# A change to a kernel

A Trainium2 kernel in raw Bass. Each change is traced through the code before it is run; then its result is given, and at the end why.

## The inputs

From the reference program:

~~~python
kernel_name = 'mk_flamingo_gated_d1_seqx_r4_a57a69'
~~~

The reference program's inputs, by name, type and shape:

~~~text
x: float32 [1, 2048, 256]
ctx_1024: float32 [1, 1601, 256]
mask_1x1xSxS2_bk0: bool [1, 1, 2048, 1601]
g_xattn: float32 [1]
g_ffn: float32 [1]
L0_xattn_Wq: float32 [256, 1024]
L0_xattn_Wk: float32 [256, 1024]
L0_xattn_Wv: float32 [256, 1024]
L0_xattn_Wo: float32 [1024, 256]
L0_ffn_Wg: float32 [8, 256]
L0_ffn_W1: float32 [8, 512, 256]
L0_ffn_W2: float32 [8, 512, 256]
L0_ffn_W3: float32 [8, 256, 512]
~~~

## The kernel

This version passes the check below. Parts that the changes do not touch are left out, as marked.

~~~python
from contextlib import ExitStack
import concourse.bass as bass
from concourse import mybir
F32 = mybir.dt.float32
BF16 = mybir.dt.bfloat16
I32 = mybir.dt.int32
U8 = mybir.dt.uint8
ALU = mybir.AluOpType
ACT = mybir.ActivationFunctionType
AX = mybir.AxisListType
P = 128
S = 2048
SK = 1601
D = 256
H = 16
HD = 64
KT = D // P
NT = S // P
HP = H // 2
GT = 4
GQ = GT * P
NR = NT // GT
CHUNKS = NR * HP
DUOS = CHUNKS * GT
NB = 4
BK = 400
LASTK = SK - (NB - 1) * BK
LAST0 = (NB - 1) * BK
# ... lines 29 to 31 left out
SKP = LAST0 + LASTP
VW = HD + 1
# ... lines 34 to 36 left out
TAIL = LASTK - (NS - 1) * P
RING_P = 8
MASKED = float(2.0 ** 125)
EPS = 1e-5
NE = 8
FH = 512
HT = FH // P
# ... lines 44 to 49 left out
RSQRT_BITS = float(0x5f3759df)
# ... lines 51 to 55 left out
MASK_DMAS = 4
MT = NT // MASK_DMAS
ROUTE0 = HP * GT + 15
LAST_STAGE = 29
BESIDE = ((0, 1, 2, 3), (4, 5, 6, 7), (8, 9, 10), (12, 13, 14), (15, 16), (17, 18, 19, 20, 21), (22, 23), (24, 25), (26, 27), (28, 29))
# ... lines 61 to 68 stand in the diff
LAST_WO = DUOS + 10
STEPS_FAST = DUOS + 12
def block_of(b):
    last = b == NB - 1
    return b * BK, LASTK if last else BK, STRIP if last else BK // NS
def build(nc, x, ctxT, mask, g_xattn, g_ffn, Wq, Wk, Wv, Wo, WgT, W1T, W2T, W3T, out):
    with ExitStack() as ctx:
# ... lines 76 to 79 left out
        def sem(name):
            return ctx.enter_context(nc.semaphore(name))
        xs = sb("xs", [P, NT, D], F32)
        ident = sb("ident", [P, P], F32)
        ones = sb("ones", [P, P], F32)
        before = sb("before", [P, P], F32)
# ... lines 86 to 90 left out
        word_max = sb("word_max", [P, 2, NT], F32)
        rowflag = sb("rowflag", [P, 4], F32)
        plainflag = sb("plainflag", [1, 1], I32)
# ... lines 94 to 108 left out
        both = sb("both", [P, 2 * GT, NE], F32)
# ... lines 110 to 133 left out
        with ExitStack() as attn:
            xnT = sb("xnT", [P, KT, S], F32, attn)
            wq_sb = sb("wq_sb", [P, KT, H * HD], F32, attn)
            with ExitStack() as fast:
                biases = sb("biases", [P, NT, LASTK], BF16, fast)
                kT = sb("kT", [P, HP, LASTK], F32, fast)
                qT = sb("qT", [P, 2, GQ], F32, fast)
                v_sb = sb("v_sb", [P, NS, H, HD], F32, fast)
# ... lines 142 to 147 left out
                with ExitStack() as filling:
                    wv_sb = sb("wv_sb", [P, KT, H * HD], F32, filling)
# ... lines 150 to 153 left out
                wk_sb = sb("wk_sb", [P, KT, H * HD], F32, fast)
                xn = sb("xn", [P, GT, D], F32, fast)
            with ExitStack() as slow:
                g_ctxT = sb("g_ctxT", [P, KT, SKP], F32, slow)
                g_v = sb("g_v", [STRIP, NB * NS, H, VW], F32, slow)
                g_wv = sb("g_wv", [P, KT, H * HD], F32, slow)
                o_rows = sb("o_rows", [P, H * HD], F32, slow)
                g_oT = sb("g_oT", [P, HP, P], F32, slow)
                g_wk = sb("g_wk", [P, KT, H * HD], F32, slow)
# ... lines 163 to 181 left out
            yg = sb("yg", [P, 3, D], F32, ffn)
        ps_s = [psum(f"ps_s{n}") for n in range(4)]
        ps_t = [psum("ps_t0"), psum("ps_t1")]
        ps_o = psum("ps_o")
# ... lines 186 to 195 stand in the diff
        tanh_ready = sem("tanh_ready")
        flag_step, flag_sum, flag_ready = sem("flag_step"), sem("flag_sum"), sem("flag_ready")
        xnT_ps, xnT_ready = sem("xnT_ps"), sem("xnT_ready")
        q_ps, q_ready = sem("q_ps"), sem("q_ready")
        k_ps, k_ready = sem("k_ps"), sem("k_ready")
# ... lines 201 to 245 left out
        def write_pads(eng, e0, e1):
            eng.wait_ge(pads_made, 2)
            eng.wait_ge(pad_rows_ready, 1)
            for e in range(e0, e1):
                row = eng.value_load(pad_row[0:1, e:e + 1], min_val=0, max_val=(NE - 1) * REGION + S)
                eng.dma_start(x_regrouped[bass.ds(row, P), :], pads[:, :]).then_inc(padded, 16)
        def load_expert(eng, e):
            for n, w, k in ((0, W1T, KT), (1, W2T, KT), (2, W3T, HT)):
                eng.dma_start(w_sb[:, e, n * KT * FH:(n + 1) * KT * FH].rearrange("p (k n) -> p k n", k=k),
                              w[e].rearrange("(k p) n -> p k n", p=P)).then_inc(expert_in[e], 16)
        def tiles_there(eng):
            eng.wait_ge(sched_ready, 7)
            return eng.value_load(n_tiles[0:1, 0:1], min_val=FULL, max_val=NG)
        def last_tile(eng):
            return eng.value_load(n_tiles[0:1, 1:2], min_val=FULL - 1, max_val=NG - 1)
        def table(eng, row, s, top_value):
            return eng.value_load(sched[0:1, row, bass.ds(s, 1)], min_val=0, max_val=top_value)
        def scores_bank(u):
            return ps_s[u % 4] if u < 2 * BURST else (ps_s + ps_t)[(u - 2 * BURST) % 5]
# ... lines 265 to 281 stand in the diff
            eng.wait_ge(probs_ready, 2 * PRE)
            eng.wait_ge(inv_ready, PRE - 1)
            eng.wait_ge(scaled, PRE - 1)
            eng.wait_ge(blocks_ready, PRE - 2)
        def q_bank(c):
            return ps_a if c < QUERIES_T else ps_t[1]
        def wo_bank(g, half):
            return ps_s[2 + half] if g == CHUNKS // 2 - 1 else ps_a
        def half_bank(r, half):
            return ps_s[2] if isinstance(r, int) and r == NR - 1 and half == 1 else ps_a
        def last_block_only(eng):
            eng.wait_ge(flag_ready, 1)
            return eng.value_load(plainflag[0:1, 0:1], min_val=0, max_val=1) == 1
# ... lines 295 to 298 left out
        def counts_bank(r):
            return ps_o if isinstance(r, int) and r == NR - 2 else ps_a
        def turned_banks(d):
            return ((ps_s[3], ps_t[1]), (ps_t[0], ps_s[0]), (ps_s[1], ps_s[2]), (ps_s[3], ps_t[1]))[d - LAST_DUO]
        def pv_bank(c):
            return ps_s[0] if c == CHUNKS - 1 else ps_o
        def regroup(eng, c, g, b):
            strips = len(range(g, BLOCKS, 4))
            eng.dma_start(probsT[32 * g:32 * g + 32, c % 2, 0:strips, b, :, :],
# ... lines 308 to 312 left out
        CONSTS = 10
        @block.sync
        def _(sp):
# ... lines 316 to 340 stand in the diff
            sp.dma_start(wg_sb[:, :, :], WgT.rearrange("(k p) e -> p k e", p=P)).then_inc(wg_in, 16)
            def store(g):
                sp.wait_ge(group_added, g + 1)
# ... lines 344 to 379 left out
            with sp.If(last_block_only(sp)):
                sp.wait_ge(pads_set, 2)
                for c in range(CHUNKS - 1):
# ... lines 383 to 385 left out
                    for g in range(4):
                        for b in range(2 if c == CHUNKS - 2 else 3):
# ... lines 388 to 390 left out
                sp.wait_ge(probsT_in[0], 16 * REGROUP * CHUNKS // 2)
                sp.wait_ge(probsT_in[1], 16 * REGROUP * (CHUNKS // 2 - 1))
                sp.wait_ge(q_ready, CHUNKS)
# ... lines 394 to 408 left out
                sp.wait_ge(pv_ready, CHUNKS)
# ... lines 410 to 415 left out
            with sp.Else():
                settled(sp)
                sp.dma_start(g_wk[:, :, :], Wk.rearrange("(k p) n -> p k n", p=P)).then_inc(g_w_in, 16)
# ... lines 419 to 438 left out
            for s in range(FULL, NG):
                sp.wait_ge(xg_in[s % RING], 16 * 5 * (s // RING + 1))
                with sp.If(there > s):
# ... lines 442 to 450 stand in the diff
            pool.memset(v_sb[:, NS - 1, :, :], 0.0).then_inc(pads_ready, 1)
# ... lines 452 to 458 stand in the diff
            pool.affine_select(out=before[:, :], in_=before[:, :], compare_op=ALU.is_gt, fill=0.0, base=0,
                               pattern=[[1, P]], channel_multiplier=-1).then_inc(const_ready, 1)
            for tile, base, step, n in ((rank, NE, -1, NE), (number, 0, 1, NE), (fill, 0, P, NT), (turn, 0, 1, NSCHED)):
                pool.iota(tile[:, :], pattern=[[step, n]], base=base, channel_multiplier=0,
                          allow_small_or_imprecise_dtypes=True).then_inc(const_ready, 1)
            pool.iota(row_no[:, :], pattern=[[P, NT + 1]], base=0, channel_multiplier=1,
                      allow_small_or_imprecise_dtypes=True).then_inc(const_ready, 1)
            def mask_biases(c):
                pool.wait_ge(mask_in[c], 16)
                pool.tensor_scalar(biases[:, c * MT:(c + 1) * MT, :], mask8[:, c * MT:(c + 1) * MT, LAST0:SK],
                                   -MASKED, MASKED, ALU.mult, ALU.add).then_inc(biases_ready, 1)
            pool.wait_ge(pads_made, 1)
            pool.wait_ge(const_ready, CONSTS)
            pool.tensor_copy(pads[:, ID_COL:], row_no[:, NT:]).then_inc(pads_made, 1)
            pool.tensor_scalar(taken[:, :], number[:, :], float(REGION), None, ALU.mult).then_inc(pads_made, 1)
# ... lines 474 to 517 left out
            def scale(d):
                pool.wait_ge(inv_ready, d + 1)
                u = 2 * d % RING_P
                duo = probs[:, u:u + 2, 0:LASTK]
                pool.tensor_tensor(duo, duo, inv_sum[:, u:u + 2].unsqueeze(2).to_broadcast([P, 2, LASTK]), ALU.mult)\
                    .then_inc(scaled, 1)
            def step_of(n):
# ... lines 525 to 531 stand in the diff
                if 1 <= n <= DUOS:
                    scale(n - 1)
                r, s = group_of(n)
                if r is not None:
                    routing(r, s)
            for n in range(PRE):
                step_of(n)
            def fast_attention():
                for n in range(PRE, STEPS_FAST):
                    step_of(n)
                pool.wait_ge(scaled, DUOS)
            def full_attention():
                settled(pool)
                pool.memset(g_ctxT[:, :, SK:], 0.0).then_inc(g_pads, 1)
                pool.memset(g_v[:, :, :, HD:], 1.0).then_inc(g_pads, 1)
# ... lines 547 to 590 left out
        @block.scalar
        def _(act):
            def gates_tanh():
                act.wait_ge(g_in, 32)
# ... lines 595 to 601 stand in the diff
            def move_xnT(c):
                act.wait_ge(xnT_ps, c + 1)
                act.copy(xnT[:, c % 2, c // 2 * GQ:(c // 2 + 1) * GQ], ps_t[c % 2][:, :]).then_inc(xnT_ready, 1)
# ... lines 605 to 611 stand in the diff
                               accum_out=word_max[:, 0, c:c + 1]).then_inc(words_seen, 1)
            def routing(r, s):
                if s in (9, 10):
                    half = s - 9
# ... lines 616 to 627 left out
            def exps(d):
                for u in (2 * d, 2 * d + 1):
                    b = u % RING_P
                    act.wait_ge(masked_ready, u + 1)
                    act.activation(probs[:, b, 0:LASTK], probs[:, b, 0:LASTK], ACT.Exp, bias=neg_max[:, b:b + 1],
                                   scale=-1.0, accum_out=sum_exp[:, b:b + 1]).then_inc(probs_ready, 1)
            def values(c):
# ... lines 635 to 638 left out
                act.copy(v_sb[0:w, s, 8 * half:8 * half + 8, :],
                         ps_o[0:w, :].rearrange("p (h d) -> p h d", h=8)).then_inc(v_ready, 1)
# ... lines 641 to 646 left out
            def move_turned(d):
                act.wait_ge(turned_ps, d - LAST_DUO + 1)
                bank, c, t = turned_banks(d)[1], CHUNKS - 1, d % GT
# ... lines 650 to 653 left out
            def step_of(n):
                if n == PRE:
# ... lines 656 to 658 left out
                if n - 1 in K_STEPS:
                    keys(K_STEPS[n - 1])
# ... lines 661 to 665 left out
                if n % 4 == 1 and 0 <= n // 4 - 3 < CHUNKS:
# ... lines 667 to 670 left out
                r, s = group_of(n)
                if r is not None:
                    routing(r, s)
                if n < DUOS:
# ... lines 675 to 698 stand in the diff
                for n in range(PRE, STEPS_FAST):
                    step_of(n)
                act.wait_ge(probs_ready, 2 * DUOS)
                act.wait_ge(oT_ready, CHUNKS)
            def full_attention():
# ... lines 704 to 710 left out
                for c in range(2 * NB * NS):
                    act.wait_ge(g_v_ps, c + 1)
                    half, w = c % 2, block_of(c // 2 // NS)[2]
                    act.copy(g_v[0:w, c // 2, 8 * half:8 * half + 8, 0:HD],
                             ps_s[half][0:w, :].rearrange("p (h d) -> p h d", h=8)).then_inc(g_v_ready, 1)
                with act.Fori(0, NT) as i:
# ... lines 717 to 720 left out
                    with act.Fori(0, HP) as pair:
                        n = HP * i + pair
                        for b in range(NB):
                            act.wait_ge(g_k_ps, NB * n + b + 1)
                            act.mul(g_k[:, 0:block_of(b)[1]], ps_a[:, 0:block_of(b)[1]], -1.0).then_inc(g_k_ready, 1)
# ... lines 726 to 729 left out
                        for odd in range(2):
                            for b in range(NB):
                                w = block_of(b)[2]
                                act.wait_ge(g_probsT_ps, 2 * NB * n + NB * odd + b + 1)
                                act.copy(g_probsT[0:w, :], ps_t[0][0:w, :]).then_inc(g_probsT_ready, 1)
                    for half in range(2):
                        act.wait_ge(g_oT_ps, 2 * i + half + 1)
                        act.copy(g_oT[:, 4 * half:4 * half + 4, :],
                                 [ps_t[1], ps_a][half][:, :].rearrange("p (c n) -> p c n", c=4)).then_inc(g_oT_ready, 1)
# ... lines 739 to 743 left out
            def experts():
                def silu_of(s):
# ... lines 746 to 748 left out
                    act.activation(silu[:, :], ps_s[0][:, :], ACT.Silu).then_inc(silu_ready, 1)
                def copy_gatedT(s):
# ... lines 751 to 753 left out
                    act.copy(gatedT[:, :, :], ps_t[0][:, :].rearrange("p (k n) -> p k n", k=HT)).then_inc(gatedT_ready, 1)
# ... lines 755 to 781 left out
        def _(dve):
            def rsqrt(n, inv, t, a, values, counter, done):
                if n > 0:
                    dve.wait_ge(counter, done + n)
# ... lines 786 to 800 left out
            def mean_and_rsqrt(t0, t1, done):
# ... lines 802 to 805 left out
                for n in range(11):
                    rsqrt(n, stat[:, 0, t0:t1], stat[:, 1, t0:t1], stat[:, 2, t0:t1], mean_var[:, t0:t1, 1], ln, done)
                dve.wait_ge(ln, done + 11)
# ... lines 809 to 811 left out
                   .then_inc(xn_ready, 1)
            def mask_words(c):
                dve.wait_ge(mask_in[c], 16)
# ... lines 815 to 820 stand in the diff
                normalise(t)
# ... lines 822 to 828 stand in the diff
                dve.tensor_scalar(rowflag[:, 2:3], rowflag[:, 0:1], 0.0, None, ALU.is_equal).then_inc(flag_step, 1)
                dve.tensor_scalar(rowflag[:, 3:4], rowflag[:, 1:2], 0.0, None, ALU.is_gt).then_inc(flag_step, 1)
                dve.wait_ge(flag_step, 4)
# ... lines 832 to 838 stand in the diff
                ranks = rank[:, :].unsqueeze(1).to_broadcast([P, GT, NE])
                c, n_c = n // 6, n % 6
                if n == 0:
                    dve.wait_ge(logits_ready, r + 1)
                else:
                    dve.wait_ge(chosen_step, 11 * r + n)
                if n_c == 0:
                    ins = dve.tensor_reduce(top[:, c, :], logits[:, :, :], AX.X, ALU.max)
                if n_c == 1:
                    ins = dve.tensor_tensor(won[:, :, :], logits[:, :, :], spread(top[:, c, :]), ALU.is_equal)
                if n_c == 2:
                    ins = dve.tensor_tensor(won[:, :, :], won[:, :, :], ranks, ALU.mult)
                if n_c == 3:
                    ins = dve.tensor_reduce(pick[:, :], won[:, :, :], AX.X, ALU.max)
                if n_c == 4:
                    ins = dve.tensor_tensor(chosen[:, c, :, :], ranks, spread(pick[:, :]), ALU.is_equal)
# ... lines 855 to 912 left out
            def schedule(phase, ops):
# ... lines 914 to 920 left out
                for n in ops:
# ... lines 922 to 962 left out
                    if n == 20:
                        ins = dve.tensor_scalar(n_tiles[:, 1:2], ends[:, NE - 1:], float(N1 - 1), None, ALU.add) if last else \
# ... lines 965 to 970 left out
                    if n == 23:
                        ins = dve.tensor_scalar(used_rows[:, :], used[:, :], float(P), None, ALU.mult)
                    ins.then_inc(route, 1)
                if count - 1 in ops:
                    dve.wait_ge(route, SCHED_OPS * phase + count)
                    dve.tensor_scalar(sched[:, 1, s0:s1], experts_of, float(NE - 1), None, ALU.min).then_inc(sched_ready, 1)
                    dve.tensor_scalar(sched[:, 0, s0:s1], rows_of, float(NOWHERE), None, ALU.min).then_inc(sched_ready, 1)
# ... lines 978 to 984 left out
            def mask_and_max(d):
# ... lines 986 to 988 left out
                for u in (2 * d, 2 * d + 1):
# ... lines 990 to 993 left out
                    dve.tensor_tensor_reduce(probs[:, b, 0:LASTK], scores_bank(u)[:, 0:LASTK], biases[:, tile, :],
                                             HD ** -0.5, 3e38, ALU.add, ALU.min, neg_max[:, b:b + 1])\
# ... lines 996 to 1009 left out
            def move_turned(d):
                dve.wait_ge(turned_ps, d - LAST_DUO + 1)
                bank, c, t = turned_banks(d)[0], CHUNKS - 1, d % GT
# ... lines 1013 to 1016 left out
            def residual(g, half):
                t0 = GT * (g // 4) + 2 * half
                dve.wait_ge(wo_ps, 2 * g + half + 1)
                if g == CHUNKS // 2 - 1:
# ... lines 1021 to 1028 left out
            def step_of(n):
                if n == PRE - 1:
                    flag_everywhere()
                if PRE <= n < PRE + 4:
                    statistics(GT + 3 * (n - PRE), GT + 3 * (n - PRE) + 3)
                if n == PRE + 4:
                    mean_and_rsqrt(GT, NT, 11)
                if PRE + 5 <= n < PRE + 11:
                    for t in (2 * (n - PRE - 5), 2 * (n - PRE - 5) + 1):
# ... lines 1038 to 1043 left out
                    residual((n - 19) // 8, 0)
                if n % 8 == 7 and n >= 23:
                    residual((n - 23) // 8, 1)
                if n == LAST_WO + 1:
# ... lines 1048 to 1055 stand in the diff
                if r is not None:
                    routing(r, s)
                if n == PRE - 3:
                    mask_flag()
# ... lines 1060 to 1064 left out
                if n in (129, 131):
                    if n == 129:
                        dve.wait_ge(pv_ready, CHUNKS - 2)
# ... lines 1068 to 1072 left out
            for n in range(PRE):
                step_of(n)
            def fast_attention():
                for n in range(PRE, STEPS_FAST):
                    step_of(n)
            def full_attention():
# ... lines 1079 to 1087 left out
                with dve.Fori(0, NT) as i:
# ... lines 1089 to 1094 left out
                    with dve.Fori(0, HP) as pair:
# ... lines 1096 to 1099 left out
                        for b in range(NB):
                            k0, keys, _ = block_of(b)
                            for odd in range(2):
                                dve.wait_ge(g_scores_ready, 2 * NB * n + 2 * b + odd + 1)
                                dve.sem_inc(carried, 1)
                                dve.tensor_tensor_reduce(g_probs[:, odd, k0:k0 + keys], ps_s[odd][:, 0:keys],
                                                         g_bias[:, k0:k0 + keys], HD ** -0.5, 3e38, ALU.add, ALU.min,
                                                         g_min[:, odd, b:b + 1]).then_inc(g_masked_ready, 1)
                        dve.wait_ge(g_masked_ready, 2 * NB * n + 2 * NB + 2)
                        for odd in range(2):
                            dve.tensor_reduce(g_min[:, odd, 4:5], g_min[:, odd, 0:NB], AX.X, ALU.min).then_inc(g_min_ready, 1)
                        for odd in range(2):
                            dve.wait_ge(g_pv_block, 2 * NB * n + NB * odd + NB + 1)
                            dve.reciprocal(g_min[:, odd, 5:6], ps_o[:, HD:VW]).then_inc(g_inv_ready, 1)
                            dve.wait_ge(g_inv_ready, 2 * n + odd + 1)
                            dve.tensor_scalar(o_rows[:, bass.ds(pair * P + odd * HD, HD)], ps_o[:, 0:HD],
                                              g_min[:, odd, 5:6], None, ALU.mult).then_inc(g_o_ready, 1)
                    dve.wait_ge(g_wo_ps, i + 1)
                    dve.scalar_tensor_tensor(out=xs[:, i, :], in0=ps_s[2][:, 0:D], scalar=tanh_g[:, 0:1],
# ... lines 1119 to 1130 left out
            def experts():
                def gate(s):
# ... lines 1133 to 1136 left out
                    dve.tensor_tensor(gated[:, :], ps_s[1][:, :], silu[:, :], ALU.mult).then_inc(gated_ready, 1)
                def weigh(s, slot, buf):
# ... lines 1139 to 1145 left out
                    dve.tensor_scalar(yg[:, buf, :], ps_o[:, 0:D], mine[:, W_COL - D:W_COL - D + 1], None, ALU.mult)\
# ... lines 1147 to 1175 left out
                fast_attention()
                experts()
            with dve.Else():
                full_attention()
# ... lines 1180 to 1192 stand in the diff
                i, p = c // HP, c % HP
                for k in range(KT):
                    mm = pe.matmul(q_bank(c)[:, :], wq_sb[:, k, p * P:(p + 1) * P], xnT[:, k, i * GQ:(i + 1) * GQ],
                                   start=(k == 0), stop=(k == KT - 1))
                mm.then_inc(q_ps, 1)
            def transpose_xn(c):
# ... lines 1199 to 1202 left out
                for t in range(GT):
                    tile = xn[:, t, :] if c < 2 else xn_late[:, t0 - GT + t, :]
                    mm = pe.transpose(ps_t[c % 2][:, t * P:(t + 1) * P], tile[:, k * P:(k + 1) * P], ident[:, :])
                mm.then_inc(xnT_ps, 1)
            def routing(r, s):
                if s in (8, 9):
# ... lines 1209 to 1213 left out
                    for t in range(2):
                        for k in range(KT):
                            mm = pe.transpose(half_bank(r, half)[:, (KT * t + k) * P:(KT * t + k + 1) * P],
                                              rows[:, 0, 2 * half + t, k * P:(k + 1) * P], ident[:, :])
                    mm.then_inc(rowsT_ps, 1)
                if s == 12:
                    pe.wait_ge(wg_in, 16)
                    pe.wait_ge(rowsT_ready, 2 * r + 2)
                    for t in range(GT):
                        for k in range(KT):
                            mm = pe.matmul(ps_a[:, t * NE:(t + 1) * NE], rowsT[:, t, k, :], wg_sb[:, k, :],
                                           start=(k == 0), stop=(k == KT - 1))
                    mm.then_inc(logits_ps, 1)
                if s == 17:
                    pe.wait_ge(both_ready, 3 * r + 3)
                    if counts_bank(r) is ps_o:
                        pe.wait_ge(oT_ready, CHUNKS - 2)
                    else:
                        pe.wait_ge(logits_ready, r + 1)
                    pe.matmul(counts_bank(r)[:, 0:CN * NE], ones[:, :], counts[:, :, :].rearrange("p t e -> p (t e)"),
                              start=True, stop=False)
                    pe.matmul(counts_bank(r)[:, 0:GT * NE], before[:, :], both[:, GT:, :].rearrange("p t e -> p (t e)"),
                              start=False, stop=True).then_inc(counts_ps, 1)
            def scores(d):
                c, t = d // GT, d % GT
# ... lines 1239 to 1245 stand in the diff
                    pe.wait_ge(masked_ready, 2 * d - (3 if d >= BURST + 2 else 2))
                for k0, k1 in ((0, 201), (201, LASTK)):
                    for odd in range(2):
                        h0 = odd * HD
                        mm = pe.matmul(scores_bank(2 * d + odd)[:, k0:k1], qT[h0:h0 + HD, c % 2, t * P:(t + 1) * P],
                                       kT[h0:h0 + HD, c % HP, k0:k1], start=True, stop=True)
                        if k0:
                            mm.then_inc(scores_ready, 1)
            def values(c):
                s, half = c // 2, c % 2
                w = TAIL if s == NS - 1 else P
                if c == 0:
                    pe.wait_ge(wv_in, 16)
                else:
                    pe.wait_ge(v_ready, c)
                for k in range(KT):
                    mm = pe.matmul(ps_o[0:w, :], ctx_last[:, k, s * P:s * P + w],
                                   wv_sb[:, k, half * 512:(half + 1) * 512], start=(k == 0), stop=(k == KT - 1))
                mm.then_inc(v_ps, 1)
            def turn(d):
                pe.wait_ge(scaled, d + 1)
                pe.wait_ge(masked_ready, min(2 * d + 4, 2 * DUOS))
                pe.wait_ge(q_ready, CHUNKS)
# ... lines 1269 to 1271 left out
                for odd in range(2):
                    for s in range(NS):
                        w = min(P, PW - s * P)
                        mm = pe.transpose(turned_banks(d)[odd][0:w, s * P:(s + 1) * P],
                                          probs[:, (2 * d + odd) % RING_P, s * P:s * P + w], ident[:, :])
                mm.then_inc(turned_ps, 1)
            def probs_v(c, part):
                if part == 0:
# ... lines 1280 to 1282 left out
                    if c == CHUNKS - 1:
                        pe.wait_ge(turned[0], 2 * GT)
                        pe.wait_ge(turned[1], 2 * GT)
                    else:
# ... lines 1287 to 1289 left out
                        if c == CHUNKS - 2:
                            pe.wait_ge(counts_ready, NR - 1)
                for s in (2 * part, 2 * part + 1):
                    for odd in range(2):
                        mm = pe.matmul(pv_bank(c)[odd * HD:(odd + 1) * HD, :], v_sb[:, s, 2 * (c % HP) + odd, :],
                                       probsT[:, c % 2, s, :, odd, :], start=(s == 0), stop=(s == NS - 1))
                if part == 1:
                    mm.then_inc(pv_ready, 1)
            def out_projection(g, half):
                pe.wait_ge(oT_ready, 2 * g + 2)
                for n in range(2):
                    t = 2 * half + n
                    for c in (2 * g, 2 * g + 1):
                        mm = pe.matmul(wo_bank(g, half)[:, n * D:(n + 1) * D], oT[:, c % 4, t * P:(t + 1) * P], wo_sb[:, c % HP, :],
                                       start=(c == 2 * g), stop=(c == 2 * g + 1))
                mm.then_inc(wo_ps, 1)
            def halves_before(n):
                return max(0, min(CHUNKS, (n - 15) // 4))
# ... lines 1308 to 1314 stand in the diff
                elif n % 2 == 0 and n < DUOS:
                    scores(n)
                    scores(n + 1)
                if 2 <= n < 2 + 2 * NS:
                    values(n - 2)
                if n in K_STEPS:
                    if K_STEPS[n] == 4:
                        pe.wait_ge(wk1_in, 16)
                    keys(K_STEPS[n])
                if XN_STEP <= n < XN_STEP + 3:
                    if n == XN_STEP:
                        pe.wait_ge(k_ready, HP)
# ... lines 1327 to 1337 left out
                if n % 4 == 1:
                    if n // 4 + 1 == 4:
                        pe.wait_ge(w_in[1], 16)
                    if n // 4 + 1 < QUERIES_T:
                        queries(n // 4 + 1)
                if n % 4 == 2 and 0 <= (n - 18) // 4 < CHUNKS:
                    if n < 4 * QUERIES_T:
                        pe.wait_ge(q_ready, min(n // 4 + 2, QUERIES_T))
# ... lines 1346 to 1352 left out
                if n % 4 == 3 and QUERIES_T <= n // 4 + 2 < CHUNKS:
# ... lines 1354 to 1356 left out
                    pe.wait_ge(q_ready, c)
                    queries(c)
                if n % 4 == 0 and 0 <= (n - 12) // 4 < CHUNKS - 1:
# ... lines 1360 to 1364 left out
                if n == 133:
                    probs_v(CHUNKS - 1, 0)
                    probs_v(CHUNKS - 1, 1)
                if s in (8, 9, 12, 17):
# ... lines 1369 to 1380 stand in the diff
                for n in range(PRE, STEPS_FAST):
                    step_of(n)
                pe.wait_ge(x2_ready, CHUNKS - 2)
            def full_attention():
# ... lines 1385 to 1387 left out
                pe.wait_ge(q_ready, 1)
# ... lines 1389 to 1392 left out
                for c in range(2 * NB * NS):
# ... lines 1394 to 1396 left out
                    for k in range(KT):
                        mm = pe.matmul(ps_s[half][0:w, :], g_ctxT[:, k, k0 + s * w:k0 + (s + 1) * w],
                                       g_wv[:, k, half * 512:(half + 1) * 512], start=(k == 0), stop=(k == KT - 1))
                    mm.then_inc(g_v_ps, 1)
                pe.wait_ge(g_v_ready, 2 * NB * NS)
                with pe.Fori(0, NT) as i:
                    pe.wait_ge(g_x2_ready, i + 1)
                    for half in range(2):
                        pe.wait_ge(g_q_ready, 2 * i + half + 1)
                        for pair in range(4):
                            for k in range(KT):
                                mm = pe.matmul(ps_a[:, pair * P:(pair + 1) * P],
                                               wq_sb[:, k, (4 * half + pair) * P:(4 * half + pair + 1) * P],
                                               xnT[:, k, bass.ts(i, P)], start=(k == 0), stop=(k == KT - 1))
                        mm.then_inc(g_q_ps, 1)
                    pe.wait_ge(g_q_ready, 2 * i + 3)
                    pe.sem_inc(carried, 1)
                    with pe.Fori(0, HP) as pair:
                        n = HP * i + pair
                        pe.wait_ge(g_staged, 2 * n + 2)
                        for b in range(NB):
                            k0, keys, _ = block_of(b)
                            pe.wait_ge(g_k_ready, NB * n + b + 1)
                            for k in range(KT):
                                mm = pe.matmul(ps_a[:, 0:keys], g_wk_pair[:, k, :], g_ctxT[:, k, k0:k0 + keys],
                                               start=(k == 0), stop=(k == KT - 1))
                            mm.then_inc(g_k_ps, 1)
                            pe.wait_ge(g_k_ready, NB * n + b + 2)
                            for odd in range(2):
                                pe.wait_ge(g_masked_ready, 2 * NB * n + 2 * b + odd + 1)
                                pe.matmul(ps_s[odd][:, 0:keys], g_q[odd * HD:(odd + 1) * HD, :],
                                          g_k[odd * HD:(odd + 1) * HD, 0:keys], start=True, stop=True)\
                                  .then_inc(g_scores_ready, 1)
                        for odd in range(2):
                            pe.wait_ge(g_probs_ready, 2 * n + odd + 1)
                            pe.wait_ge(g_o_ready, 2 * n + odd + 1)
                            for b in range(NB):
                                k0, _, w = block_of(b)
                                pe.wait_ge(g_probsT_ready, 2 * NB * n + NB * odd + b + 1)
                                for s in range(NS):
                                    mm = pe.transpose(ps_t[0][0:w, s * P:(s + 1) * P],
                                                      g_probs[:, odd, k0 + s * w:k0 + (s + 1) * w], ident[:, :])
                                mm.then_inc(g_probsT_ps, 1)
                                pe.wait_ge(g_probsT_ready, 2 * NB * n + NB * odd + b + 2)
                                for s in range(NS):
                                    mm = pe.matmul(ps_o[:, 0:VW], g_probsT[0:w, s * P:(s + 1) * P],
                                                   g_v[0:w, b * NS + s, bass.ds(2 * pair + odd, 1), :].squeeze(1),
                                                   start=(b == 0 and s == 0), stop=(b == NB - 1 and s == NS - 1))
                                mm.then_inc(g_pv_block, 1)
                    pe.wait_ge(g_o_ready, H * i + H + 1)
                    for half in range(2):
                        for p in range(4):
                            mm = pe.transpose([ps_t[1], ps_a][half][:, p * P:(p + 1) * P],
                                              o_rows[:, (4 * half + p) * P:(4 * half + p + 1) * P], ident[:, :])
                        mm.then_inc(g_oT_ps, 1)
                    pe.wait_ge(g_oT_ready, 2 * i + 2)
                    for p in range(HP):
                        mm = pe.matmul(ps_s[2][:, 0:D], g_oT[:, p, :], wo_sb[:, p, :], start=(p == 0), stop=(p == HP - 1))
                    mm.then_inc(g_wo_ps, 1)
# ... lines 1456 to 1461 left out
            def experts():
                def hidden(s, buf, expert, n, bank, done):
                    for k in range(KT):
                        mm = pe.matmul(bank[:, :], xgT[:, buf, k, :],
                                       w_sb[:, bass.ds(expert, 1), (n * KT + k) * FH:(n * KT + k + 1) * FH].squeeze(1),
                                       start=(k == 0), stop=(k == KT - 1))
                    mm.then_inc(done, 1)
# ... lines 1469 to 1478 left out
                def transpose_gated(s):
                    pe.wait_ge(gated_ready, s + 1)
                    pe.wait_ge(gatedT_ready, s + 1)
                    for k in range(HT):
                        mm = pe.transpose(ps_t[0][:, k * P:(k + 1) * P], gated[:, k * P:(k + 1) * P], ident[:, :])
                    mm.then_inc(gatedT_ps, 1)
                def project_down(s, expert):
                    pe.wait_ge(gatedT_ready, s + 2)
                    pe.wait_ge(y_ready, s + 1)
                    for k in range(HT):
                        mm = pe.matmul(ps_o[:, 0:D], gatedT[:, k, :], w_sb[:, bass.ds(expert, 1), 2 * KT * FH + k * D:2 * KT * FH + (k + 1) * D].squeeze(1), start=(k == 0), stop=(k == HT - 1))
                    mm.then_inc(y_ps, 1)
# ... lines 1491 to 1562 left out
~~~

## The check

Each version is built for the chip and then run in the instruction-level simulator with its race detector on. The run must end, and the outputs must be finite and agree with the reference within bounds. A version can fail by a data race, a semaphore race, a deadlock, NaN or inf, wrong values, a read of memory that it has not written, or a refusal by the build. The simulator fills memory that was never written with NaN and refuses most reads of bytes that still belong to an earlier tile. The race detector takes semaphore waits and drains, with what follows from them, as order. Queue order serves between TensorE's matmuls and transposes, except in the row-tile case below; on another engine it does not order a compute instruction's write after an earlier compute instruction's read, whatever the distance. It also counts as data races, when nothing orders them, two engines on one PSUM bank and 32-partition quadrant, reads included; two matmuls from different row tiles of one tiling mode into one bank and quadrant; and two Pool instructions in which different Q7 cores both read or both write the same 16 partitions, the cores being counted from each operand's start partition. A wait on an engine's compute instruction covers its earlier compute instructions. Most reads of SBUF or PSUM bytes last written under another tensor's name are refused, padding included.

## Change 1, to the kernel above

~~~diff
--- before.py
+++ after.py
@@ -61,8 +61,12 @@
 SCHED_TILES = {2: (1, range(0, 12)), 3: (1, range(12, 24)), 7: (2, range(0, 11)), 8: (2, range(11, 22))}
 SCHED_STEP = 103
 LAST_DUO = DUOS - GT
-PRE = 6
-K_STEPS = {0: 2, 6: 3, 7: 4, 8: 5, 10: 6, 12: 7}
+WARM = 16
+WORDS_DVE = (1,)
+WORDS_ACT = {1: 2, 4: 3}
+WORDS_LAST = {0: 1, 1: 2, 3: 3}
+PRE = 8
+K_STEPS = {6: 3, 8: 4, 9: 5, 10: 6, 12: 7}
 BURST = 24
 QUERIES_T = HP
 XN_STEP = 20
@@ -186,10 +190,10 @@
         ps_a = psum("ps_a")
         x_in, w_in, g_in = [sem(f"x{g}_in") for g in range(NR)], [sem("w0_in"), sem("w1_in")], sem("g_in")
         wo_in = sem("wo_in")
-        kv_in, wk1_in, wv_in = sem("kv_in"), sem("wk1_in"), sem("wv_in")
+        kv_in, wk0_in, wk1_in, wv_in = sem("kv_in"), sem("wk0_in"), sem("wk1_in"), sem("wv_in")
         mask_in = [sem(f"mask{c}_in") for c in range(MASK_DMAS)]
         mask_pad, biases_ready = sem("mask_pad"), sem("biases_ready")
-        words_seen, mask_seen = sem("words_seen"), sem("mask_seen")
+        words_seen, words_of, mask_seen = sem("words_seen"), sem("words_of"), sem("mask_seen")
         const_ready, pads_ready = sem("const_ready"), sem("pads_ready")
         ln_stat, ln = sem("ln_stat"), sem("ln")
         std_ready, xn_ready = sem("std_ready"), sem("xn_ready")
@@ -265,17 +269,19 @@
         def settled(eng):
             eng.wait_ge(w_in[0], 16)
             eng.wait_ge(w_in[1], 16)
+            eng.wait_ge(wk0_in, 16)
             eng.wait_ge(wk1_in, 16)
             eng.wait_ge(wo_in, 16)
             eng.wait_ge(wv_in, 16)
             eng.wait_ge(g_in, 32)
             eng.wait_ge(pads_set, 2)
-            eng.wait_ge(k_ready, 3)
+            eng.wait_ge(k_ready, 4)
             eng.wait_ge(xnT_ready, 2)
             eng.wait_ge(biases_ready, MASK_DMAS)
-            eng.wait_ge(words_seen, MASK_DMAS)
+            eng.wait_ge(words_seen, MASK_DMAS - len(WORDS_DVE))
+            eng.wait_ge(words_of, len(WORDS_DVE))
             eng.wait_ge(mask_seen, MASK_DMAS)
-            eng.wait_ge(q_ready, 2)
+            eng.wait_ge(q_ready, 3)
             eng.wait_ge(v_ps, PRE - 2)
             eng.wait_ge(v_ready, PRE - 3)
             eng.wait_ge(masked_ready, 2 * PRE)
@@ -316,25 +322,26 @@
             def load_x(g):
                 sp.dma_start(xs[:, GT * g:GT * g + GT, :], x[g * GQ:(g + 1) * GQ, :].rearrange("(t p) d -> p t d", p=P))\
                   .then_inc(x_in[g], 16)
-            def load_half(w_tile, w, half, done):
-                c0, c1 = half * H * HD // 2, (half + 1) * H * HD // 2
+            def load_part(w_tile, w, c0, c1, done):
+                c0, c1 = c0 * P, c1 * P
                 sp.dma_start(w_tile[:, :, c0:c1], w[:, c0:c1].rearrange("(k p) n -> p k n", p=P)).then_inc(done, 16)
             def load_mask(c):
                 sp.dma_start(mask8[:, c * MT:(c + 1) * MT, 0:SK], mask[c * MT * P:(c + 1) * MT * P, :]
                              .rearrange("(t p) k -> p t k", p=P)).then_inc(mask_in[c], 16)
             load_x(0)
             sp.dma_start(ctx_last[:, :, 0:LASTK], ctxT[:, LAST0:].rearrange("(k p) n -> p k n", p=P)).then_inc(kv_in, 16)
-            load_half(wk_sb, Wk, 0, kv_in)
-            load_half(wq_sb, Wq, 0, w_in[0])
+            load_part(wk_sb, Wk, 0, 2, kv_in)
+            load_part(wq_sb, Wq, 0, 4, w_in[0])
+            load_part(wk_sb, Wk, 2, 4, wk0_in)
             sp.wait_ge(mask_pad, 1)
             load_mask(0)
             sp.dma_start(wv_sb[:, :, :], Wv.rearrange("(k p) n -> p k n", p=P)).then_inc(wv_in, 16)
             for c in range(1, MASK_DMAS):
                 load_mask(c)
-            load_half(wk_sb, Wk, 1, wk1_in)
+            load_part(wk_sb, Wk, 4, 8, wk1_in)
             for g in range(1, NR):
                 load_x(g)
-            load_half(wq_sb, Wq, 1, w_in[1])
+            load_part(wq_sb, Wq, 4, 8, w_in[1])
             sp.dma_start(gates[:, 0:1], g_xattn.partition_broadcast(P)).then_inc(g_in, 16)
             sp.dma_start(gates[:, 1:2], g_ffn.partition_broadcast(P)).then_inc(g_in, 16)
             sp.dma_start(wo_sb[:, :, :], Wo.rearrange("(k p) n -> p k n", p=P)).then_inc(wo_in, 16)
@@ -442,9 +449,10 @@
                     sp.wait_ge(added, 16 * (s + 1))
         @block.gpsimd
         def _(pool):
+            pool.memset(ones[:, :], 1.0).then_inc(const_ready, 1)
             pool.memset(mask8[:, :, SKP - 4:], 0).then_inc(mask_pad, 1)
             pool.memset(ident[:, :], 0.0).then_inc(const_ready, 1)
-            pool.wait_ge(const_ready, 1)
+            pool.wait_ge(const_ready, 2)
             pool.affine_select(out=ident[:, :], in_=ident[:, :], compare_op=ALU.not_equal, fill=1.0, base=0,
                                pattern=[[-1, P]], channel_multiplier=1).then_inc(const_ready, 1)
             pool.memset(probs[:, :, LASTK:], 0.0).then_inc(pads_set, 1)
@@ -452,7 +460,6 @@
             pool.memset(both[:, 0:GT, :], 0.0).then_inc(pads_ready, 1)
             pool.memset(used[:, :], 0.0).then_inc(pads_ready, 1)
             pool.memset(used_rows[:, :], 0.0).then_inc(pads_ready, 1)
-            pool.memset(ones[:, :], 1.0).then_inc(const_ready, 1)
             pool.memset(pads[:, :], 0.0).then_inc(pads_made, 1)
             pool.memset(before[:, :], 1.0).then_inc(const_ready, 1)
             pool.wait_ge(const_ready, 4)
@@ -525,7 +532,8 @@
                 if n < MASK_DMAS:
                     mask_biases(n)
                 if n == PRE - 1:
-                    pool.wait_ge(words_seen, MASK_DMAS)
+                    pool.wait_ge(words_seen, MASK_DMAS - len(WORDS_DVE))
+                    pool.wait_ge(words_of, len(WORDS_DVE))
                     pool.wait_ge(mask_seen, MASK_DMAS)
                     pool.wait_ge(biases_ready, MASK_DMAS)
                     pool.memset(probsT[:, :, NS - 1, :, :, :], 0.0).then_inc(pads_set, 1)
@@ -595,7 +603,7 @@
                 act.activation(tanh_g[:, :], gates[:, :], ACT.Tanh).then_inc(tanh_ready, 1)
             def keys(p):
                 act.wait_ge(k_ps, p + 1)
-                act.mul(kT[:, p, :], (ps_s[p] if p < 2 else ps_t[p % 2])[:, 0:LASTK], -1.0).then_inc(k_ready, 1)
+                act.mul(kT[:, p, :], (ps_s[2 + p] if p < 2 else ps_t[p % 2])[:, 0:LASTK], -1.0).then_inc(k_ready, 1)
             def queries(c):
                 act.wait_ge(q_ps, c + 1)
                 act.copy(qT[:, c % 2, :], q_bank(c)[:, :]).then_inc(q_ready, 1)
@@ -605,7 +613,7 @@
             def mask_words(c):
                 act.wait_ge(mask_in[c], 16)
                 if c >= 1:
-                    act.wait_ge(words_seen, c)
+                    act.wait_ge(words_seen, len([b for b in range(c) if b not in WORDS_DVE]))
                 words = mask8[:, c * MT:(c + 1) * MT, :].bitcast(I32)
                 act.activation(blocksT[:, 1, 0:5, :, :].rearrange("p c u n -> p (c u n)")[:, 0:MT * LAST0 // 4]
                                .rearrange("p (t n) -> p t n", t=MT), words[:, :, 0:LAST0 // 4], ACT.Copy,
@@ -675,24 +683,25 @@
                     exps(n)
                 if n % 4 == 0 and QUERIES_T < n // 4 + 2 <= CHUNKS:
                     queries(n // 4 + 1)
-                if n + 1 < MASK_DMAS:
-                    mask_words(n + 1)
-                if n % 4 in (2, 3) and 0 <= (n - 6) // 4 < CHUNKS - 1:
+                if n in WORDS_ACT:
+                    mask_words(WORDS_ACT[n])
+                if n % 4 in (2, 3) and 1 <= (n - 6) // 4 < CHUNKS - 1 or n in (PRE, PRE + 1):
                     c = (n - 6) // 4
-                    if n == 6:
+                    if n == PRE:
                         act.wait_ge(pads_set, 2)
                     act.wait_ge(blocks_ready, GT * (c + 1))
                     if c >= 2:
                         act.wait_ge(pv_ready, c - 1)
-                    for g in (0, 1) if n % 4 == 2 else (2, 3):
+                    for g in (0, 1) if n % 2 == 0 else (2, 3):
                         for b in (2, 3) if c == CHUNKS - 2 else (3,):
                             regroup(act, c, g, b)
             keys(0)
-            keys(1)
             move_xnT(0)
             move_xnT(1)
+            keys(1)
+            mask_words(0)
             queries(0)
-            mask_words(0)
+            keys(2)
             for n in range(PRE):
                 step_of(n)
             def fast_attention():
@@ -815,6 +824,9 @@
                 words = mask8[:, c * MT:(c + 1) * MT, :].bitcast(I32)
                 dve.tensor_reduce(word_max[:, 1, c * MT:(c + 1) * MT], words[:, :, LAST0 // 4:], AX.X, ALU.max)\
                    .then_inc(mask_seen, 1)
+                if c in WORDS_DVE:
+                    dve.tensor_reduce(word_max[:, 0, c:c + 1], words[:, :, 0:LAST0 // 4], AX.XY, ALU.max)\
+                       .then_inc(words_of, 1)
             statistics(0, GT)
             mean_and_rsqrt(0, GT, 0)
             for t in range(GT):
@@ -822,7 +834,8 @@
             mask_words(0)
             def mask_flag():
                 dve.wait_ge(mask_seen, MASK_DMAS)
-                dve.wait_ge(words_seen, MASK_DMAS)
+                dve.wait_ge(words_seen, MASK_DMAS - len(WORDS_DVE))
+                dve.wait_ge(words_of, len(WORDS_DVE))
                 dve.tensor_reduce(rowflag[:, 0:1], word_max[:, 0, 0:MASK_DMAS], AX.X, ALU.max).then_inc(flag_step, 1)
                 dve.tensor_reduce(rowflag[:, 1:2], word_max[:, 1, :], AX.X, ALU.min).then_inc(flag_step, 1)
                 dve.wait_ge(flag_step, 2)
@@ -832,7 +845,7 @@
                 dve.tensor_tensor(rowflag[:, 0:1], rowflag[:, 2:3], rowflag[:, 3:4], ALU.mult).then_inc(flag_step, 1)
             def flag_everywhere():
                 dve.wait_ge(flag_sum, 1)
-                dve.tensor_scalar(plainflag[:, :], ps_t[1][0:1, 0:1], float(P), None, ALU.is_equal).then_inc(flag_ready, 1)
+                dve.tensor_scalar(plainflag[:, :], ps_t[0][0:1, 0:1], float(P), None, ALU.is_equal).then_inc(flag_ready, 1)
             def choose_experts(r, n):
                 def spread(v):
                     return v.unsqueeze(2).to_broadcast([P, GT, NE])
@@ -1048,8 +1061,8 @@
                     residual(CHUNKS // 2 - 1, 1)
                 if n < DUOS:
                     mask_and_max(n)
-                if n + 1 < MASK_DMAS:
-                    mask_words(n + 1)
+                if n in WORDS_LAST:
+                    mask_words(WORDS_LAST[n])
                 if 2 <= n < LAST_DUO + 2:
                     transpose_blocks(n - 2)
                 r, s = group_of(n)
@@ -1180,13 +1193,16 @@
                 experts()
         @block.tensor
         def _(pe):
+            pe.wait_ge(const_ready, 1)
+            for n in range(WARM):
+                pe.matmul(ps_o[:, 0:P], ones[:, :], ones[:, :], start=True, stop=True)
             pe.wait_ge(const_ready, CONSTS)
             pe.wait_ge(kv_in, CTX_WK)
             def keys(p):
                 if p >= 4:
                     pe.wait_ge(k_ready, p - 1)
                 for k in range(KT):
-                    mm = pe.matmul((ps_s[p] if p < 2 else ps_t[p % 2])[:, 0:LASTK], wk_sb[:, k, p * P:(p + 1) * P],
+                    mm = pe.matmul((ps_s[2 + p] if p < 2 else ps_t[p % 2])[:, 0:LASTK], wk_sb[:, k, p * P:(p + 1) * P],
                                    ctx_last[:, k, 0:LASTK], start=(k == 0), stop=(k == KT - 1))
                 mm.then_inc(k_ps, 1)
             def queries(c):
@@ -1239,7 +1255,9 @@
                 if t == 0:
                     pe.wait_ge(q_ready, c + 1)
                     if c < HP:
-                        pe.wait_ge(k_ready, max(2, c + 1))
+                        pe.wait_ge(k_ready, c + 1)
+                if d == 1:
+                    pe.wait_ge(k_ready, 2)
                 if d == BURST + 2:
                     pe.wait_ge(xnT_ready, 2 * NR)
                 if d >= 2:
@@ -1308,7 +1326,8 @@
             def step_of(n):
                 if n == PRE - 1:
                     pe.wait_ge(flag_step, 5)
-                    pe.matmul(ps_t[1][0:1, 0:1], ones[:, 0:1], rowflag[:, 0:1], start=True, stop=True).then_inc(flag_sum, 1)
+                    pe.wait_ge(k_ready, 3)
+                    pe.matmul(ps_t[0][0:1, 0:1], ones[:, 0:1], rowflag[:, 0:1], start=True, stop=True).then_inc(flag_sum, 1)
                 r, s = group_of(n)
                 if n < BURST:
                     scores(n)
@@ -1369,12 +1388,14 @@
                     pe.wait_ge(x2_ready, halves_before(n))
                     routing(r, s)
             keys(0)
-            keys(1)
             transpose_xn(0)
             transpose_xn(1)
+            keys(1)
             pe.wait_ge(w_in[0], 16)
             pe.wait_ge(xnT_ready, 2)
             queries(0)
+            pe.wait_ge(wk0_in, 16)
+            keys(2)
             for n in range(PRE):
                 step_of(n)
             def fast_attention():
~~~

### Trace

1. Diff in order.
 - Constants: PRE 6→8; K_STEPS drops 0:2 and moves keys 4 and 5 to steps 8 and 9; new WORDS tables.
 - New semaphores wk0_in, words_of.
 - settled: new counts (k_ready 4, q_ready 3, words_seen 3, words_of 1, wk0_in 16).
 - SP: load_part; Wk comes in three pieces, Wq in two.
 - Pool: the `ones` memset goes first; the wait for ident becomes 2; the memset over probsT also waits on words_of.
 - ACT: key banks ps_s[2+p]; mask_words wait and placement; regroup of chunk 0 moved to steps 8 and 9; new prologue order.
 - DVE: a reduce for words of mask 1; mask_flag waits; the flag is read from ps_t[0].
 - PE: 16 warm matmuls into ps_o; key banks; scores waits; flag into ps_t[0]; new prologue order.

2. const_ready. The Pool increments run ones 1, ident 2, ident select 3, before 4, then before's select, four iotas and row_no, which gives 10 = CONSTS. The ident select waits 2, so ident is written. The select on `before` waits 4, reached by before's memset as it was earlier. PE's `wait_ge(const_ready, 1)` is met first by the `ones` memset, which leads a FIFO queue. The warm matmuls thus read written ones.

3. Warm matmuls write `ps_o[:, 0:P]`. The next user is values(0), also on PE with full 128-row operands, so queue order and one row tile cover it. ACT reads ps_o only after v_ps, whose matmul comes later.

4. Weight pieces. Columns 0:256 go on kv_in, 256:512 on wk0_in, 512:1024 on wk1_in. keys(0) and keys(1) use 0:256, after CTX_WK. That constant's value is left out, but kv_in still receives two DMAs. keys(2) follows `wk0_in`, and keys(3) at n=6 uses 384:512 after it. keys(4) waits wk1_in. Wq 0:512 serves queries 0 to 3, and the wait on w_in[1] stands at index 4.

5. Key banks against scores. keys(0) is in ps_s[2], keys(1) in ps_s[3]. scores(0), u=0,1, writes ps_s[0] and ps_s[1], which nobody has used, and waits k_ready 1 for kT chunk 0. scores(1) writes ps_s[2] and ps_s[3]; can ACT still be reading them? `if d == 1: pe.wait_ge(k_ready, 2)` makes both copies finished. scores(2) reuses ps_s[0:2] after masked_ready 2.

6. Banks ps_t. transpose_xn(0) and (1) fill ps_t[0] and ps_t[1]; PE waits xnT_ready 2 before keys(2) in ps_t[0]. keys(3) at n=6 takes ps_t[1], free since the same wait. The flag at n=7 writes ps_t[0] after `pe.wait_ge(k_ready, 3)`, so keys(2) is copied. keys(4) at n=8 overwrites ps_t[0] that DVE reads in flag_everywhere; is that ordered? Step 8 is in fast_attention, entered on last_block_only, which waits flag_ready 1, and DVE raises that with the read itself. keys(5) at n=9 waits k_ready 4, the copy of keys(3) on ACT at n=7. keys(6) waits 5 and keys(7) waits 6, copied on ACT at n=9 and n=10; scores up to those steps are already issued, so there is no cycle.

7. Prologue cycles. ACT runs keys(0), moves, keys(1), mask_words(0), queries(0), keys(2); PE issues keys(0), two transposes, keys(1), queries(0), keys(2). The orders agree. mask_words(0) depends on mask_pad and a DMA that nothing on ACT holds up.

8. mask_words on ACT runs c=0 in the prologue, c=2 at n=1, c=3 at n=4. Waits: c=2 needs words_seen 1, c=3 needs 2; the total is 3 = MASK_DMAS − 1. Its scratch is blocksT[:, 1], which transpose_blocks(4) presumably fills on DVE at n=6 (chunk 1). Could DVE write before ACT's pass at n=4 ends? mask_flag runs on DVE at n=PRE−3=5 and waits words_seen 3, all of ACT's passes. Steps 2 to 5 transpose duos 0 to 3, chunk 0. The move of PRE therefore keeps this order.

9. DVE words. WORDS_LAST gives 1 at n=0, 2 at n=1, 3 at n=3, and 0 is in the prologue: mask_seen reaches 4. The added reduce takes [P,4,300] int32 over XY into word_max[:, 0, 1:2], one fp32 per partition; its bytes 0:1200 are loaded under mask_in[1]. ACT wrote sums, this writes a maximum. The test is `is_equal` 0; if mask bytes are 0 or 1, words are nonnegative, so both are zero together. mask_flag waits words_of 1 before reading the column. VectorE reduces along free dimensions, as here.

10. Pool at n=7 memsets probsT where mask8 apparently lay. It waits words_seen 3, words_of 1, mask_seen 4 and biases_ready 4, which covers every mask reader, the new one included. None of those needs Pool step 7.

11. Flag chain. DVE ends mask_flag at n=5 with flag_step 5; PE at n=7 waits it, and DVE at n=7 waits flag_sum. PE reaches 7 through scores(6), needing masked_ready 10 from DVE n=4. No cycle.

12. Regroup on ACT. For n=8 and 9, c=0, with g pairs (0,1) and (2,3). From n=10, c=1 and on; n%2 chooses the same pairs as n%4 in (2,3). The last c is unchanged. Chunk 0 still gets each piece once, after pads_set 2 at n==PRE and blocks_ready 4. PE needs it only at n=12. Steps 8 and 9 lie after the If, so the slow path starts no regroup. The wait by which DVE reuses blocksT buffer 0 at n=10 is left out.

13. settled after steps 0..7: values 0..5 issued gives v_ps 6; blocks 6; scaled 7; masked 16; probs 16. keys(3) on ACT at n=7 gives k_ready 4. q_ready 3 needs ACT's copy of queries(2), whose line is left out. The former count of 2 after steps 0..5 excludes a copy at n=5. PE at n=18 waits q_ready 6 for queries(5), issued at 17, so a copy at n%4==0 would need ACT at n=20, hence scores(20), and would hang. The copy falls at n=6 or 7, so 3 is met.

14. Later PRE-relative work: statistics at 8..11, mean at 12, normalise at 13..18, before XN_STEP 20. PE may wait there, but DVE 18 needs only scores(18).

15. Weighing. The riskiest access is keys(4) into ps_t[0] over the flag, closed by the flag_ready wait in last_block_only. Next is the ACT scratch in blocksT, closed by mask_flag at n=5. No fault was found; what remains rests on left-out lines of the PRE-relative steps. The forecast is a pass.

Verdict before the run: it passes the check (chance of passing: 83 in 100).

### Result

The version passed the check. It also gave the right result on a Trainium2 chip.

## Why change 1 passed

A near version failed with a data race:

~~~text
PsumBankConflict: PSUM bank conflict (core 0): Activation READ(ps_t1) and the earlier PE WRITE(ps_t1) both use PSUM bank 5, partitions 0-31, and nothing orders them: the earlier instruction is PE instruction #77 and engine Activation is only synchronized with PE instructions through #76.
Prior Instruction I-10181 :  PE Matmult wait:S[flag_step]>=5 out=[dt.float32@ps_t1_set:[[512, 1], [1, 1]]] in=[dt.float32@rowflag_set:[[4, 128], [1, 1]], dt.float32@ones_set:[[128, 128], [1, 1]]] start_tensor_calc=True stop_tensor_calc=True tile_size=(128, 32) tile_position=(0, 0)  update:S[flag_sum]++1
[cut]
~~~

From that version to this one:

~~~diff
--- before.py
+++ after.py
@@ -67,5 +67,5 @@
 WORDS_LAST = {0: 1, 1: 2, 3: 3}
 PRE = 8
-K_STEPS = {6: 3, 7: 4, 8: 5, 10: 6, 12: 7}
+K_STEPS = {6: 3, 8: 4, 9: 5, 10: 6, 12: 7}
 BURST = 24
 QUERIES_T = HP
@@ -846,5 +846,5 @@
             def flag_everywhere():
                 dve.wait_ge(flag_sum, 1)
-                dve.tensor_scalar(plainflag[:, :], ps_t[1][0:1, 0:1], float(P), None, ALU.is_equal).then_inc(flag_ready, 1)
+                dve.tensor_scalar(plainflag[:, :], ps_t[0][0:1, 0:1], float(P), None, ALU.is_equal).then_inc(flag_ready, 1)
             def choose_experts(r, n):
                 def spread(v):
@@ -1327,5 +1327,6 @@
                 if n == PRE - 1:
                     pe.wait_ge(flag_step, 5)
-                    pe.matmul(ps_t[1][0:1, 0:1], ones[:, 0:1], rowflag[:, 0:1], start=True, stop=True).then_inc(flag_sum, 1)
+                    pe.wait_ge(k_ready, 3)
+                    pe.matmul(ps_t[0][0:1, 0:1], ones[:, 0:1], rowflag[:, 0:1], start=True, stop=True).then_inc(flag_sum, 1)
                 r, s = group_of(n)
                 if n < BURST:
~~~

The place most easily broken is the one-column flag matmul that PE issues at n = PRE − 1 = 7. By then keys(3) has gone out at n=6 into ps_t[1]. ACT copies it only in its own step 7, since `keys(K_STEPS[n - 1])` lags one step.

The near version put the flag in ps_t[1] with only `pe.wait_ge(flag_step, 5)`, which follows from DVE's work and says nothing of ACT's copy. The message names that write and an Activation READ(ps_t1) synchronized with PE only through #76. Counting PE's matmuls and transposes up to the flag gives 32 before step 0 (16 warm, 16 in the prologue), 28 in scores(0) to scores(6), 10 in values(0) to values(4), 4 in queries(1) and queries(2), and 2 in keys(3). That makes 76, so #76 is the last matmul of keys(3), #77 is the flag, and the read is ACT's keys(3) copy, which waits only for that matmul's k_ps. The rule, from the check and the PSUM page: two engines on one bank and quadrant must be ordered, reads included.

Here the flag goes to ps_t[0], last used by keys(2), and `pe.wait_ge(k_ready, 3)` puts it after ACT's third key copy. The bank must then survive until DVE reads the flag. `8: 4` in K_STEPS moves keys(4), the next writer of ps_t[0], out of step 7 to step 8, inside fast_attention. The shared last_block_only waits flag_ready, which DVE's read raises; PE's own branch line is left out. No run shown here keeps keys(4) at 7 with the flag in ps_t[0]. keys(5) at 9 waits k_ready 4, the ps_t[1] copy.

The trace in hindsight. The forecast was right. Step 6 decided it: it follows ps_t[0] from keys(2) through the flag to keys(4), cites `pe.wait_ge(k_ready, 3)` and flag_ready, and places the ACT copy of keys(3) at n=7, the read that met the near version's flag. It did not say that ps_t[1] would have collided.

Recounted and holding: CONSTS 10, words_seen 3, v_ps 6, masked_ready 16, k_ready 4. 

Step 6 assumes that PE enters through last_block_only, a left-out line. Step 13's copy of queries(2) is also left out, and its "excludes a copy at n=5" is a guess, since a wait for 2 also passes at 3; either way the count is 3 by n=7. Steps 4 and 12 lean on the unseen CTX_WK and blocksT wait. The pass shows no fault from these in the run.

To carry over. When a step constant or key schedule moves, list for each shared PSUM bank the writer before and after the moved matmul, and find the wait that covers the other engine's pending copy of the first and, ahead of the second, the reader of the moved matmul.
